# A change to a kernel

A Trainium2 kernel in raw Bass. Each change is traced through the code before it is run; then its result is given, and at the end why.

## The inputs

From the reference program:

~~~python
kernel_name = 'mk_flamingo_gated_d2_seqx_r8_1cd242'
~~~

The reference program's inputs, by name, type and shape:

~~~text
x: float32 [32, 128, 128]
ctx_1024: float32 [32, 77, 128]
g_xattn: float32 [2]
g_ffn: float32 [2]
L0_xattn_wq: float32 [128, 1024]
L0_xattn_wk: float32 [128, 1024]
L0_xattn_wv: float32 [128, 1024]
L0_xattn_wo: float32 [1024, 128]
L0_xattn_bo: float32 [128]
L0_xattn_w1: float32 [128, 512]
L0_xattn_b1: float32 [512]
L0_xattn_w2: float32 [512, 128]
L0_xattn_b2: float32 [128]
L0_xattn_ln1_g: float32 [128]
L0_xattn_ln1_b: float32 [128]
L0_xattn_ln2_g: float32 [128]
L0_xattn_ln2_b: float32 [128]
L0_ffn_gate_w: float32 [64, 128]
L0_ffn_gate_bias: float32 [64]
L0_ffn_Wg: float32 [64, 88, 128]
L0_ffn_Wu: float32 [64, 88, 128]
L0_ffn_Wd: float32 [64, 128, 88]
L0_ffn_Sg: float32 [176, 128]
L0_ffn_Su: float32 [176, 128]
L0_ffn_Sd: float32 [128, 176]
L1_xattn_Wq: float32 [32, 128]
L1_xattn_bq: float32 [32]
L1_xattn_Wk: float32 [32, 128]
L1_xattn_bk: float32 [32]
L1_xattn_Wv: float32 [128, 128]
L1_xattn_bv: float32 [128]
L1_ffn_scale: float32 [128]
L1_ffn_gate_w: float32 [16, 128]
L1_ffn_gate_b: float32 [16]
L1_ffn_mlp1_w: float32 [16, 256, 128]
L1_ffn_mlp1_b: float32 [16, 256]
L1_ffn_mlp2_w: float32 [16, 128, 128]
L1_ffn_mlp2_b: float32 [16, 128]
~~~

## The kernel

This version passes the check below. Parts that the changes do not touch are left out, as marked.

~~~python
import math
from contextlib import ExitStack
import numpy as np
import concourse.bass as bass
from concourse import mybir
F32 = mybir.dt.float32
BF16 = mybir.dt.bfloat16
I32 = mybir.dt.int32
U32 = mybir.dt.uint32
ALU = mybir.AluOpType
ACT = mybir.ActivationFunctionType
AX_X = mybir.AxisListType.X
# ... lines 13 to 23 left out
CHUNKS = 2
TC = B // CHUNKS
G = 4
GC = TC // G
# ... lines 28 to 36 left out
class Steps:
# ... lines 38 to 47 left out
    def loop(self, lo, hi, body, per):
        start = self.base + self.k
        with self.eng.Fori(lo, hi) as i:
            self.base, self.k = (i - lo) * per + start, 0
            body(i)
            assert self.k == per, self.k
        self.base, self.k = start + (hi - lo) * per, 0
def build(nc, a):
    one = lambda i: bass.ds(i, 1)
    ctx = ExitStack()
    with ctx:
# ... lines 59 to 92 left out
        TE = sb("TE", [P, CHUNKS, 2], I32)
        TER = sb("TER", [1, CHUNKS * SLOTS], I32)
# ... lines 95 to 156 left out
        xs = [nc.dram_tensor(f"sorted_rows{c}", [SLOTS * P, D], F32).ap() for c in range(CHUNKS)]
        ys = [nc.dram_tensor(f"sorted_out{c}", [SLOTS * P, D], F32).ap() for c in range(CHUNKS)]
        te_d = nc.dram_tensor("slot_experts", [CHUNKS, SLOTS], I32).ap()
# ... lines 160 to 162 left out
        ld_x = [sem(f"ld_tokens{i}") for i in range(CHUNKS)]
# ... lines 164 to 440 left out
        def layer2_pe(pe):
# ... lines 442 to 526 left out
            pe.wait_ge(e_hte, CHUNKS * SS)
            pe.wait_ge(e_ye, CHUNKS * SS)
# ... lines 529 to 564 left out
        def _(sp):
# ... lines 566 to 576 left out
            for c in range(1, CHUNKS):
                lo, hi = chunk_tiles(c)
                sp.dma_start(X[:, lo:hi, :], a["x"][:, lo:hi, :]).then_inc(ld_x[c], 16)
                sp.dma_start(CTX[:, lo:hi, :], a["ctx"][:, lo:hi, :]).then_inc(ld_x[c], 16)
# ... lines 581 to 586 left out
            for c in range(CHUNKS):
# ... lines 588 to 594 left out
            for c in range(CHUNKS):
# ... lines 596 to 614 left out
                for q in range(SS // 4 - 1):
                    four(q)
                    if c == 0:
                        if q == 2:
                            sp.wait_ge(t_rw, CHUNKS)
# ... lines 620 to 640 left out
        def _(pool):
# ... lines 642 to 650 left out
            def scatter(c):
                pool.wait_ge(t_rw, c + 1)
                pool.wait_ge(zeroed, 16 * CHUNKS)
# ... lines 654 to 667 left out
            def gather(c):
                lo, hi = chunk_tiles(c)
                for i in range(2):
                    pool.wait_ge(e_st[i], 16 * (SS // 2) * (c + 1))
                for b in range(lo, hi):
# ... lines 673 to 680 left out
            for c in range(CHUNKS):
                shared(c)
                scatter(c)
            for c in range(CHUNKS):
                gather(c)
        @block.scalar
        def _(act):
# ... lines 688 to 693 left out
            def attention(c):
                lo, hi = chunk_tiles(c)
# ... lines 696 to 725 left out
                with act.Fori(lo, hi - 1) as b:
# ... lines 727 to 735 left out
                out2(a_qt, a_qte, QT, hi - 1)
                out2(a_p, a_pe, PB, hi - 1)
                g_out(hi - 1, 0)
                g_out(hi - 1, 1)
            def mlp(c):
                lo, hi = c * GC, (c + 1) * GC
# ... lines 742 to 752 left out
                with act.Fori(lo, hi - 1) as g:
# ... lines 754 to 805 left out
            def experts(c):
# ... lines 807 to 817 left out
                def y_out(i, u, first=False):
                    act.wait_ge(e_y, o + i + 1)
                    if not first:
# ... lines 821 to 829 left out
                def body(i, r, first=False):
                    x_out(i + 2)
                    silu(i + 1, (r + 1) % 2)
                    hT_out(i, r % 2)
                    y_out(i - 1, (r - 1) % 2, first)
                body(1, 1, c == 0)
                body(2, 2, c == 0)
                with act.Fori(0, (SS - 8) // 4) as q:
                    for r in range(4):
                        body(q * 4 + (3 + r), 3 + r)
                i = 3 + (SS - 8)
                while i + 2 < SS:
                    body(i, i % 4)
# ... lines 843 to 849 left out
            for c in range(CHUNKS):
# ... lines 851 to 853 left out
            for c in range(CHUNKS):
# ... lines 855 to 857 left out
        def _(dve):
# ... lines 859 to 883 left out
                S.done(v.tensor_tensor(mean, f(1), f(4), ALU.add))
                S.done(v.tensor_tensor(t[:, 0], f(1), f(4), ALU.subtract))
                S.step(v.tensor_tensor(w[:, 1], f(2), f(5), ALU.add))
                S.done(v.tensor_scalar(mean, mean, 0.5, None, ALU.mult))
                S.step(v.scalar_tensor_tensor(t[:, 0], t[:, 0], 0.25, t[:, 0], ALU.mult, ALU.mult))
                S.step(v.scalar_tensor_tensor(w[:, 1], w[:, 1], 1.0 / D, t[:, 0], ALU.mult, ALU.add))
                S.step(v.tensor_scalar(w[:, 0], w[:, 1], EPS, None, ALU.add))
                if twice:
                    S.step(v.scalar_tensor_tensor(w[:, 1], w[:, 0], EPS, w[:, 1], ALU.mult, ALU.add))
                guess(inv[:, 0:n], w[:, 0:n], t[:, 0:n])
                if part is None:
                    newton(inv[:, 0:n], w[:, 0:n], t[:, 0:n])
            def bn(src, dst, places):
                v.memset(PAUSE[:], 0.0)
                for i, j in zip(*places):
                    ins = v.bn_stats(dst[:, i, :], src[:, j, :])
                S.done(ins)
            mean, rstd = ST[:, 0, :], ST[:, 1, :]
            k = slice(0, NC_CTX)
            def tile_stats(tiles, rms=False, part=None):
                S.wait()
                norms(BS[:, tiles, :], mean[:, tiles], ST[:, 1:3, tiles], ST[:, 3:7, tiles], rms, part)
            def input_stats(b, i):
                v.bn_stats(BSX[:, 0, i, :], X[:, b, :])
                return v.bn_stats(BSX[k, 1, i, :], CTX[:, b, :])
            def stats_of(tiles):
                for t in range(tiles.start, tiles.stop):
                    ins = input_stats(t, t)
                S.done(ins)
            def attention_stats(tiles):
                S.wait()
                norms(BSX[:, :, tiles, :], STX[:, 0, :, tiles], STX[:, 1:3, :, tiles], STW[:, :, :, tiles], True)
            def attention(c):
                lo, hi = chunk_tiles(c)
                meanx, rstdx, bothx = (STX[:, i, 0, :] for i in range(3))
                meanc, rstdc = (STX[k, i, 1, :] for i in range(2))
                def z(b):
                    i = b - lo
                    v.tensor_scalar(ZT[:, 0:D], X[:, b, :], meanx[:, one(i)], bothx[:, one(i)], ALU.subtract, ALU.mult)
                    v.tensor_scalar(ZC, CTX[:, b, :], meanc[:, one(i)], rstdc[:, one(i)],
                                    ALU.subtract, ALU.mult).then_inc(a_z, 1)
                def next_z(b):
                    dve.wait_ge(a_t, b)
                    z(b)
                def next_stats(b):
                    S.done(input_stats(b + TC, b - lo))
                def residual(b):
                    i = b - lo
                    S.step(v.tensor_scalar(Y[:, b, :], X[:, b, :], meanx[:, one(i)], rstdx[:, one(i)],
                                           ALU.subtract, ALU.mult))
                    S.done(v.tensor_tensor(Y[:, b, :], Y[:, b, :], ROWS[:, R_BO:R_BO + D], ALU.add))
                def vn(b):
                    i = b - lo
                    S.step(v.tensor_scalar(VN, CTX[:, b, :], meanc[:, one(i)], rstdc[:, one(i)],
                                           ALU.subtract, ALU.mult))
                    S.step(v.tensor_tensor(VN, VN, ROWS[k, R_LN1G:R_LN1G + D], ALU.mult))
                    v.tensor_tensor(VN, VN, ROWS[k, R_LN1B:R_LN1B + D], ALU.add).then_inc(a_vn, 1)
                def normalise(b, j, n, squares, src, dst, done):
                    h = slice(j * H, (j + 1) * H)
                    dve.wait_ge(a_sq, b * 2 + (1 + j))
                    v.tensor_reduce(N2[0:n, h], squares.rearrange("p (h d) -> p h d", h=H), AX_X,
                                    ALU.add).then_inc(a_n2, 1)
                    dve.wait_ge(a_rt, b * 2 + (1 + j))
                    S.step(v.tensor_scalar(RN[0:n, h], RN[0:n, h], 1e-12, None, ALU.max))
                    S.step(v.reciprocal(RN[0:n, h], RN[0:n, h]))
                    v.tensor_tensor(dst.rearrange("p (h d) -> p h d", h=H), src.rearrange("p (h d) -> p h d", h=H),
                                    RN[0:n, h].unsqueeze(2).to_broadcast([n, H, DH]), ALU.mult).then_inc(done, 1)
                def queries(b):
                    normalise(b, 0, P, SQQ, bank(1, 2), QN, a_qn)
                def keys(b):
                    normalise(b, 1, NC_CTX, SQK[k, :], bank(3, 2, 0, NC_CTX), KN[k, :], a_kn)
                def y(b):
                    dve.wait_ge(a_o, b + 1)
                    v.tensor_tensor(Y[:, b, :], bank(7)[:, 0:D], Y[:, b, :], ALU.add).then_inc(a_y, 1)
                    dve.wait_ge(a_y, b + 2)
                    bn(Y, BS, ([b - lo], [b]))
                z(lo)
                if c == 0:
                    dve.wait_ge(ld_x[0], 32)
                    stats_of(slice(G, TC))
# ... lines 964 to 976 stand in the diff
                def body(b, last=False):
                    if not last:
                        next_z(b + 2)
                    if c + 1 < CHUNKS:
                        next_stats(b)
                    residual(b)
                    queries(b + 1)
                    dve.wait_ge(a_p, b + 1)
                    vn(b + 1)
                    keys(b + 1)
                    if last:
                        residual(b + 1)
                        tile_stats(slice(0, TC - 2))
# ... lines 990 to 996 stand in the diff
                y(hi - 1)
            def mlp(c):
                lo, hi = c * GC, (c + 1) * GC
                def z(g):
                    for t in range(G):
                        i = (g - lo) * G + t
                        ins = v.tensor_scalar(ZT[:, t * D:(t + 1) * D], Y[:, g * G + t, :], mean[:, one(i)],
                                              rstd[:, one(i)], ALU.subtract, ALU.mult)
                    ins.then_inc(m_z, 1)
                def x(g):
                    dve.wait_ge(m_o, g + 1)
                    tiles = bass.ds(g * G, G)
                    tmp = TMP.rearrange("p (t d) -> p t d", t=G)
                    S.step(v.tensor_tensor(tmp, bank(5).rearrange("p (t d) -> p t d", t=G), Y[:, tiles, :], ALU.add))
                    S.step(v.tensor_tensor(tmp, tmp, ROWS[:, R_B2:R_B2 + D].unsqueeze(1).to_broadcast([P, G, D]),
                                           ALU.add))
                    v.scalar_tensor_tensor(X[:, tiles, :], tmp, TG[:, 0:1], X[:, tiles, :], ALU.mult,
                                           ALU.add).then_inc(m_x, 1)
                    dve.wait_ge(m_x, g + 2)
                    bn(X, BS, ([(g - lo) * G + t for t in range(G)], [g * G + t for t in range(G)]))
                z(lo)
                dve.wait_ge(m_t, lo + 1)
                z(lo + 1)
                tile_stats(slice(TC - 2, TC))
                if c + 1 < CHUNKS:
                    attention_stats(slice(0, TC))
                def body(g):
                    dve.wait_ge(m_t, g + 2)
                    z(g + 2)
                    x(g)
                S.loop(lo, hi - 2, body, 3)
                x(hi - 2)
                dve.wait_ge(m_z, hi)
                tile_stats(slice(0, TC - G))
                x(hi - 1)
            def route(c):
                lo, hi = c * GC, (c + 1) * GC
                if c:
                    for i in range(2):
                        dve.wait_ge(p_sc[i], 16 * TOPK * (TC // 2) * c)
                else:
                    dve.wait_ge(zeroed, 16 * CHUNKS)
                def z(i):
                    for t in range(i * G, (i + 1) * G):
                        ins = v.tensor_scalar(XR[:, t, :], X[:, c * TC + t, :], mean[:, one(t)],
                                              rstd[:, one(t)], ALU.subtract, ALU.mult)
                    ins.then_inc(r_z, 1)
                z(0)
                z(1)
                z(2)
                tile_stats(slice(TC - G, TC))
                z(3)
                for i in range(GC):
                    choose(c, i)
            def choose(c, i):
                t3 = lambda x: x.rearrange("p (t e) -> p t e", t=G)
                rs, rc, ra = (x[:, 256 * i:256 * (i + 1)] for x in (RS, RC, RA))
                C = t3(rc)
                dve.wait_ge(t_s, c * GC + i + 1)
                S.step(v.tensor_tensor(C, t3(rs), ROWS[:, R_GBIAS:R_GBIAS + E].unsqueeze(1).to_broadcast([P, G, E]),
                                       ALU.add))
                N = G * NG
                c8 = rc.rearrange("p (n w) -> p n w", w=8)
                hi0, lo0 = (RB[:, 128 * k:128 * (k + 1)].rearrange("p (n w) -> p n w", w=4) for k in range(2))
                hi1, lo1, m1 = (RB[:, 256 + 64 * k:320 + 64 * k].rearrange("p (n w) -> p n w", w=2) for k in range(3))
                S.done(v.tensor_tensor(hi0, c8[:, :, 0:4], c8[:, :, 4:8], ALU.max))
                S.step(v.tensor_tensor(lo0, c8[:, :, 0:4], c8[:, :, 4:8], ALU.min))
                S.done(v.tensor_tensor(hi1, hi0[:, :, 0:2], hi0[:, :, 2:4], ALU.max))
                S.done(v.tensor_tensor(m1, hi0[:, :, 0:2], hi0[:, :, 2:4], ALU.min))
                S.step(v.tensor_tensor(lo1, lo0[:, :, 0:2], lo0[:, :, 2:4], ALU.max))
                S.step(v.tensor_tensor(lo1, lo1, m1, ALU.max))
                g12, gout = (RK[:, 48 * k:48 * (k + 1)].rearrange("p (t g) -> p t g", t=G) for k in range(2))
                g8, gl, gm = (RK[:, 96 + 32 * k:128 + 32 * k] for k in range(3))
                pair = lambda x, k: x[:, :, k].rearrange("p (t g) -> p t g", t=G)
                gl3, gm3, g83 = (x.rearrange("p (t g) -> p t g", t=G) for x in (gl, gm, g8))
                S.done(v.memset(g12[:, :, NG:NG + TOPG], GONE))
                S.done(v.tensor_tensor(g12[:, :, 0:NG], pair(hi1, 0), pair(hi1, 1), ALU.max))
                S.done(v.tensor_tensor(gm3, pair(hi1, 0), pair(hi1, 1), ALU.min))
                S.step(v.tensor_tensor(gl3, pair(lo1, 0), pair(lo1, 1), ALU.max))
                S.step(v.tensor_tensor(gl, gl, gm, ALU.max))
# ... lines 1077 to 1105 left out
            def chosen_scores(c):
                sm = RK[:, 512:512 + TC]
                S.step(v.tensor_tensor(t16(RS), t16(RS), SELB[:, :, :], ALU.mult))
                S.step(v.tensor_reduce(sm, t16(RS), AX_X, ALU.add))
                S.step(v.tensor_scalar(sm, sm, 1e-20, None, ALU.add))
                S.step(v.reciprocal(sm, sm))
                S.done(v.tensor_scalar(NSC[:, c * TC:(c + 1) * TC], sm, 2.5, TG[:, 1:2], ALU.mult, ALU.mult))
            nt, end, base = (NT[:, i, :] for i in range(3))
            def slot_counts(c):
                dve.wait_ge(t_rout, (c + 1) * NRK)
                S.wait()
                sh = [P, E, TC]
                big = RS.rearrange("p (e j) -> p e j", e=E)
                S.step(v.tensor_tensor(big, end.unsqueeze(2).to_broadcast(sh),
                                       CON[:, C_STEP:C_STEP + TC].unsqueeze(1).to_broadcast(sh), ALU.is_gt))
                S.done(v.tensor_reduce(nt, big, AX_X, ALU.add))
            def slot_table(c):
                S.wait()
                S.step(v.tensor_tensor_scan(end, NT[:, 3, :], nt, 0.0, ALU.mult, ALU.add))
                S.step(v.tensor_tensor(base, end, nt, ALU.subtract))
                S.done(v.tensor_scalar(base, base, -float(P), BIG, ALU.mult, ALU.add))
                n = SLOTS // 2
                for j in range(2):
                    w = RS[0:n, 64 * j:64 * j + 64]
                    S.done(v.tensor_scalar(w, end[0:n], CON[0:n, C_SLOT + j:C_SLOT + j + 1], None, ALU.is_le))
                S.wait()
                S.step(v.tensor_reduce(NT[0:n, 0, 0:2], RS[0:n, 0:128].rearrange("p (j e) -> p j e", j=2), AX_X, ALU.add))
                v.tensor_scalar(TE[0:n, c, :], NT[0:n, 0, 0:2], E - 1.0, None, ALU.min).then_inc(t_te, 1)
            def positions():
                S.wait()
                S.step(v.tensor_tensor(t16(RA), base.unsqueeze(1).to_broadcast([P, TC, E]), t16(RA), ALU.subtract))
                S.done(v.tensor_tensor(t16(RA), t16(RA), SELB[:, :, :], ALU.mult))
            def eight_positions():
                S.wait()
                for t in range(TC):
                    ins = v.max(t16(RK[:, 0:TC * 8])[:, t, :], t16(RA)[:, t, :])
                S.done(ins)
            def rows_of_positions(c):
                pos = POS[:, c * TC * TOPK:(c + 1) * TC * TOPK]
                slot, r4 = (RS[:, 128 * i:128 * (i + 1)].bitcast(U32) for i in range(2))
                S.wait()
                S.step(v.tensor_scalar(pos, RK[:, 0:TC * 8], -1.0, BIG, ALU.mult, ALU.add))
                S.done(v.tensor_scalar(slot, pos, 7, G - 1, ALU.logical_shift_right, ALU.bitwise_and))
                S.step(v.tensor_scalar(r4, pos, P - 1, 2, ALU.bitwise_and, ALU.logical_shift_left))
                S.step(v.tensor_tensor(slot, slot, r4, ALU.bitwise_or))
                S.step(v.tensor_scalar(pos, pos, 9, 9, ALU.logical_shift_right, ALU.logical_shift_left))
                v.tensor_tensor(pos, pos, slot, ALU.bitwise_or).then_inc(t_rw, 1)
                dve.wait_ge(t_rw, c + 1)
# ... lines 1154 to 1164 left out
            def experts(c):
# ... lines 1166 to 1177 left out
                if not c:
                    last = CHUNKS - 1
                    chosen_scores(last)
                    slot_counts(last)
                    slot_table(last)
                    positions()
                    eight_positions()
                    rows_of_positions(last)
                h(0, 0)
                def body(i, r):
                    h(i + 1, (r + 1) % 4)
                done = 0
                if c:
                    done = 3 * 12
                    dve.wait_ge(r_x, CHUNKS * GC)
                    start = (c - 1) * TC
                    def twelve(q):
                        for r in range(12):
                            body(q * 12 + r, r % 4)
# ... lines 1197 to 1200 left out
                    S.loop(0, 3, twelve, 16 + 3 * 12)
                    b = start + 12
                    for i in range(done, SS - 4):
                        body(i, i % 4)
# ... lines 1205 to 1210 left out
                if done < SS - 4:
                    def four(q):
                        for r in range(4):
                            body(q * 4 + r, r)
                    S.loop(done // 4, SS // 4 - 1, four, 3 * 4)
                if c:
                    body(SS - 4, 0)
                    add_to_x(b, start)
                    body(SS - 3, 1)
                    add_rows(b + 1, (b + 1) % 4)
                    body(SS - 2, 2)
                    add_to_x(b + 1, start)
                    tile_stats(slice(0, TC))
                else:
                    for i in range(SS - 4, SS - 1):
                        body(i, i % 4)
# ... lines 1227 to 1232 left out
            for c in range(CHUNKS):
# ... lines 1234 to 1237 left out
            for c in range(CHUNKS):
# ... lines 1239 to 1241 left out
        def _(pe):
# ... lines 1243 to 1251 left out
            def attention(c):
                lo, hi = chunk_tiles(c)
# ... lines 1254 to 1299 left out
                with pe.Fori(lo, hi - 1) as b:
# ... lines 1301 to 1307 left out
                qT(hi - 1)
                p(hi - 1)
                g(hi - 1)
                o(hi - 1)
# ... lines 1312 to 1316 left out
            def mlp(c):
                lo, hi = c * GC, (c + 1) * GC
# ... lines 1319 to 1332 left out
                with pe.Fori(lo, hi - 1) as g:
# ... lines 1334 to 1336 left out
                down(hi - 1)
            def route(c):
                lo, hi = c * GC, (c + 1) * GC
# ... lines 1340 to 1362 left out
                def down(i):
# ... lines 1364 to 1367 left out
                    else:
                        pe.wait_ge(t_s, hi)
# ... lines 1370 to 1405 left out
            def experts(c):
# ... lines 1407 to 1442 left out
                def body(i, r):
                    gu(i + 1, (r + 1) % 4)
                    T(i + 2, (r + 2) % 4)
                    hT(i)
                    down(i - 1, (r - 1) % 2)
                body(1, 1)
                body(2, 2)
                with pe.Fori(0, (SS - 8) // 4) as q:
                    for r in range(4):
                        body(q * 4 + (3 + r), (3 + r) % 4)
                i = 3 + (SS - 8)
                while i + 2 < SS:
                    body(i, i % 4)
# ... lines 1456 to 1462 left out
            for c in range(CHUNKS):
# ... lines 1464 to 1473 left out
            for c in range(CHUNKS):
# ... lines 1475 to 1537 left out
~~~

## The check

Each version is built for the chip and then run in the instruction-level simulator with its race detector on. The run must end, and the outputs must be finite and agree with the reference within bounds. A version can fail by a data race, a semaphore race, a deadlock, NaN or inf, wrong values, a read of memory that it has not written, or a refusal by the build. The simulator fills memory that was never written with NaN and refuses most reads of bytes that still belong to an earlier tile. The race detector takes semaphore waits and drains, with what follows from them, as order. Queue order serves between TensorE's matmuls and transposes, except in the row-tile case below; on another engine it does not order a compute instruction's write after an earlier compute instruction's read, whatever the distance. It also counts as data races, when nothing orders them, two engines on one PSUM bank and 32-partition quadrant, reads included; two matmuls from different row tiles of one tiling mode into one bank and quadrant; and two Pool instructions in which different Q7 cores both read or both write the same 16 partitions, the cores being counted from each operand's start partition. A wait on an engine's compute instruction covers its earlier compute instructions. Most reads of SBUF or PSUM bytes last written under another tensor's name are refused, padding included.

## Change 1, to the kernel above

~~~diff
--- before.py
+++ after.py
@@ -964,13 +964,6 @@
                     attention_stats(slice(G, TC))
                     dve.wait_ge(ld_rows, 16)
                 vn(lo)
-                if c:
-                    chosen_scores(c - 1)
-                    slot_counts(c - 1)
-                    slot_table(c - 1)
-                    positions()
-                    eight_positions()
-                    rows_of_positions(c - 1)
                 queries(lo)
                 keys(lo)
                 next_z(lo + 1)
@@ -990,7 +983,19 @@
                     y(b)
                 if c + 1 < CHUNKS:
                     dve.wait_ge(ld_x[c + 1], 32)
-                S.loop(lo, hi - 2, body, 10 if c + 1 < CHUNKS else 9)
+                first = lo
+                if c:
+                    body(lo)
+                    chosen_scores(c - 1)
+                    slot_counts(c - 1)
+                    body(lo + 1)
+                    slot_table(c - 1)
+                    positions()
+                    body(lo + 2)
+                    eight_positions()
+                    rows_of_positions(c - 1)
+                    first = lo + 3
+                S.loop(first, hi - 2, body, 10 if c + 1 < CHUNKS else 9)
                 body(hi - 2, True)
                 if c + 1 < CHUNKS:
                     next_stats(hi - 1)
~~~

### Trace

1. Hunk by hunk. Hunk one deletes, in DVE `attention(c)`, the `if c:` group of six calls between `vn(lo)` and `queries(lo)`. Hunk two replaces `S.loop(lo, hi - 2, ...)` with a form peeling `body(lo)`, `body(lo + 1)`, `body(lo + 2)` for c = 1, the six calls placed among them, and looping from `first = lo + 3`. Touched: RS, RK, RA, NT, NSC, TE, POS, with SELB, TG and CON only read, and semaphores t_rout, t_te, t_rw and that of `S`. No shape, bank or allocation changes.

2. Sizes. `RK[:, 0:TC * 8]` feeds a `slot` view 128 wide, so TC = 16. With CHUNKS = 2, chunk 1 covers tiles 16 to 31. The peeled tiles are 16, 17, 18, the loop runs 19 to 29, then `body(30, True)`. Each tile runs exactly once, in ascending order. For c = 0, `first = lo`, as before.

3. Does the `S` count hold? The instruction is built before `S.step` receives it, so a step increments and then waits. A non-last body for c = 1 counts: residual 2, queries 2, vn 2, keys 2, and the `S.done` in `bn` 1, giving 9. That equals `per`. Peeled bodies advance `self.k` with Python integers. The loop takes `start = self.base + self.k`, its middle trip 24 uses `(24 - 19) * 9 + start`, and it ends at `start + 11 * 9`. This agrees with the increments made, the six calls' steps being inside `start`.

4. Do integer indices serve the peeled bodies? `one(i)` is `bass.ds(i, 1)`, and `body(hi - 2, True)` already calls the same helpers with integers. Waits such as `a_p, b + 1` become 17, 18, 19, the values the loop would have formed. Legal operands throughout.

5. Does `chosen_scores(0)` start safely? It opens with a multiply of RS by SELB and no wait in front. Both were last written in chunk 0's `choose`, long before. The `S.step` waits of `body(16)` follow those writes, and a wait on an engine's compute instruction covers its earlier compute instructions. The read is ordered.

6. What lives across the breaks? After `slot_counts(0)`: nt, end. `body(17)` writes ZT, ZC, Y, VN, N2, RN, QN, KN and BS, none of them NT under its printed name. `slot_table` starts with `S.wait()`, covering the `S.done` of the nt reduction. After `positions()`: RA. `body(18)` writes the same set, then `eight_positions` waits and reads RA into RK. `rows_of_positions` waits again before reading RK and writing POS and RS. RS is dead across both breaks: `slot_counts` consumes it for nt, and `slot_table` rewrites it.

7. Could RS, RK or RA share bytes with QN, KN, SQQ, SQK, N2 or RN? The allocations are left out; the printed names differ and no printed line makes one a view of another. This remains the one unseen risk, since the group formerly finished before `queries(16)`.

8. Is there a write-after-read inside the group without order? The TE instruction reads NT slot 0 after a step wait; `positions` only reads base, and the next writer of slot 0 is `slot_counts(1)`, many waits later. The `r4` and `slot` writes are separated from the RS reads by stepped instructions. Nothing opens here.

9. Deadlock question. `slot_counts(0)` waits `t_rout >= NRK`. Formerly that wait stood before `queries(16)`, so its increments could not need tile 16's queries; standing later it asks for no more. In the other direction, t_te and t_rw now come after three tiles, which need PE and ACT for a_t, a_sq, a_rt, a_p and a_o. The printed users of t_rw are `scatter(c)` on Pool, `sp.wait_ge(t_rw, CHUNKS)` in the expert stores, and DVE. The chunk 1 token loads stand on SP before its later loops. No printed line makes PE or ACT attention wait for Pool. No user of t_te is printed, but TE feeds expert selection, which follows.

10. DVE's own Pool wait: `route(1)` waits `p_sc[i], 16 * TOPK * (TC // 2)`. `scatter(0)` follows t_rw = 1, raised after `body(18)`, and `route(1)` comes after `attention(1)` and `mlp(1)`. No cycle.

11. Other engines' rewrites. `route(1)` scores overwrite RS only after `r_z` from DVE `z`, printed after the whole group; `t_s` for chunk 1 follows. NSC[0:16] and POS are consumed in the experts and scatter phases, the latter behind t_rw. The group uses no PSUM, so no bank conflict is added.

12. Weighing. The riskiest new access is RA read by `eight_positions` after `body(18)`; the `S.wait()` there and the distinct names close it. The remaining doubt is hidden aliasing or a hidden t_te wait. The forecast is that the version passes.

Verdict before the run: it passes the check (chance of passing: 85 in 100).

### Result

The version passed the check. It also gave the right result on a Trainium2 chip.

## Why change 1 passed

A near version produced NaN or inf:

~~~text
NonfiniteError: sb_BS has 984 nonfinite elements, 48.046875%
~~~

From that version to this one:

~~~diff
--- before.py
+++ after.py
@@ -987,14 +987,13 @@
                 if c:
                     body(lo)
+                    chosen_scores(c - 1)
                     slot_counts(c - 1)
+                    body(lo + 1)
                     slot_table(c - 1)
-                    body(lo + 1)
                     positions()
                     body(lo + 2)
                     eight_positions()
                     rows_of_positions(c - 1)
-                    body(lo + 3)
-                    chosen_scores(c - 1)
-                    first = lo + 4
+                    first = lo + 3
                 S.loop(first, hi - 2, body, 10 if c + 1 < CHUNKS else 9)
                 body(hi - 2, True)
~~~

The place most easily broken is RS. `chosen_scores` reads and rescales the scores held there, while `slot_counts` writes flags over RS through `big`, and `slot_table` and `rows_of_positions` write it again. The deciding rule is in the code: `chosen_scores(c - 1)` must stand before `slot_counts(c - 1)`. This version keeps that order, as the kernel before the change did.

The near version ran `slot_counts` first and `chosen_scores` after `rows_of_positions`. It therefore multiplied flags and shifted integers by SELB and took a reciprocal of their sum. Its waits order the accesses, so no race is reported; the contents are wrong. Likely a sum near zero plus 1e-20 gave a huge NSC, which reached X, overflowed in the statistics and showed as "sb_BS has 984 nonfinite elements". The message names only BS; the path is inferred.

The other breaks hold. RA and SELB survive `body(lo + 1)`, and RA survives `body(lo + 2)`, because the attention body names neither. `S.wait()` opens `slot_table`, `positions` and `eight_positions`. A non-last body for chunk 1 makes 9 counts, equal to the loop's `per`.

The trace in hindsight. The forecast was right. Steps 3 and 6 carried it: counts of 9 per body, and names that do not meet.

Step 5 is unsupported where it says "Both were last written in chunk 0's `choose`". The printed lines of `choose` only read RS, after `dve.wait_ge(t_s, ...)`, so the scores come from elsewhere; the rest of `choose` is left out. The trace never stated that `chosen_scores` must precede `slot_counts`.

Step 6 is false: "After `slot_counts(0)`: nt, end." RA and SELB also live on, both read by `positions`. Its list of body writes omits PAUSE.

Step 9 is false where it says "t_te and t_rw now come after three tiles". `slot_table` raises t_te after two bodies, `body(lo)` and `body(lo + 1)`; only t_rw comes after three.

Steps 7, 9, 10 and 11 rested partly on left-out lines, as did step 3 on the body of `Steps`. The pass settles the aliasing and t_te doubts for this version.

To carry over. When a group of calls sharing a scratch buffer is split or reordered among other work, list for each call what it reads and overwrites there, and check that every reader of the old contents still comes before the first overwrite; ordered waits do not protect the values.
